# A change to a kernel

A Trainium2 kernel in raw Bass for eight cores. Each change is traced through the code before it is run; then its result is given, and at the end why.

## The inputs

From the reference program:

~~~python
kernel_name = 'mk_seq_postln_d1_jaxref_r8_d8bcbc'
_drawn_inputs = setup_inputs
def setup_inputs(seed: int=0):
    np.random.seed(seed)
    _w = jnp.asarray
    def _L0_attn_setup():
        import jax, jax.numpy as jnp
        import numpy as np
        NUM_HEADS = 16
        key = jax.random.key(seed)
        ks = jax.random.split(key, 5)
        B, S, D = (2, 256, 128)
        q = jax.random.normal(ks[0], (B, S, D), dtype=jnp.float32)
        k = jax.random.normal(ks[1], (B, S, D), dtype=jnp.float32)
        v = jax.random.normal(ks[2], (B, S, D), dtype=jnp.float32)
        in_w = jax.random.normal(ks[3], (3 * D, D), dtype=jnp.float32) * 0.02
        qkv_bias = jnp.zeros((3 * D,), dtype=jnp.float32)
        out_w = jax.random.normal(ks[4], (D, D), dtype=jnp.float32) * 0.02
        out_b = jnp.zeros((D,), dtype=jnp.float32)
        return {'q': q, 'k': k, 'v': v, 'in_w': in_w, 'qkv_bias': qkv_bias, 'out_w': out_w, 'out_b': out_b}
    _L0_attn_in = _L0_attn_setup()
    def _L0_ffn_setup():
        import jax, jax.numpy as jnp
        import numpy as np
        DIM = 128
        HIDDEN = 384
        SCALE = 1.0 / 127.0
        def _dequant(w_int, dtype):
            return w_int.astype(dtype) * jnp.asarray(SCALE, dtype)
        key = jax.random.key(seed)
        k_x, k_g, k_u, k_d = jax.random.split(key, 4)
        x = jax.random.normal(k_x, (4, 256, DIM), dtype=jnp.float32)
        w_gate = jax.random.randint(k_g, (HIDDEN, DIM), -127, 128, dtype=jnp.int32)
        w_up = jax.random.randint(k_u, (HIDDEN, DIM), -127, 128, dtype=jnp.int32)
        w_down = jax.random.randint(k_d, (DIM, HIDDEN), -127, 128, dtype=jnp.int32)
        return {'x': x, 'w_gate': w_gate, 'w_up': w_up, 'w_down': w_down}
    _L0_ffn_in = _L0_ffn_setup()
    _d = {'L0_attn_q': _L0_attn_in['q'], 'L0_attn_k': _L0_attn_in['k'], 'L0_attn_v': _L0_attn_in['v'], 'L0_attn_in_w': _L0_attn_in['in_w'], 'L0_attn_qkv_bias': _L0_attn_in['qkv_bias'], 'L0_attn_out_w': _L0_attn_in['out_w'], 'L0_attn_out_b': _L0_attn_in['out_b'], 'L0_ffn_w_gate': _L0_ffn_in['w_gate'], 'L0_ffn_w_up': _L0_ffn_in['w_up'], 'L0_ffn_w_down': _L0_ffn_in['w_down']}
    _x0 = _d['L0_attn_q']
    _d['L0_attn_q'] = jax.random.normal(jax.random.fold_in(jax.random.key(seed), 1), (8, 512, 128), dtype=_x0.dtype)
    del _x0
    return _d
def setup_inputs(seed=0):
    import zlib
    import numpy as np
    out = dict(_drawn_inputs(seed))
    spreads = {'L0_attn_qkv_bias': (0.0, 0.1), 'L0_attn_out_b': (0.0, 0.1)}
    factors = {'L0_attn_in_w': 8.0}
    for name, (base, spread) in spreads.items():
        noise = np.random.default_rng([zlib.crc32(name.encode()), seed]).standard_normal(out[name].shape)
        drawn = base * np.exp(spread * noise) if base else spread * noise
        out[name] = jnp.asarray(drawn.astype(out[name].dtype))
    for name, factor in factors.items():
        out[name] = (out[name] * factor).astype(out[name].dtype)
    return out
~~~

## The kernel

This version passes the check below. Parts that the changes do not touch are left out, as marked.

~~~python
from contextlib import ExitStack
import numpy as np
import concourse.bass as bass
from concourse import mybir
from concourse.bass_utils import run_bass_kernel_spmd
ALU = mybir.AluOpType
ACT = mybir.ActivationFunctionType
AX = mybir.AxisListType
F32 = mybir.dt.float32
BF16 = mybir.dt.bfloat16
I32 = mybir.dt.int32
NCORES = 8
P = 128
S = 512
D = 128
H = 16
HD = D // H
HID = 384
C = HID // P
J = 4
G = H // J
HALVES = 2
HALF = S // HALVES
NT = HALF // P
KT = S // P
UNITS = HALVES * G
TILES = NT * J
PAIRS = H // 2
SLOTS = 8
# ... lines 30 to 45 stand in the diff
EPS = 1e-5
# ... lines 47 to 60 stand in the diff
    out_rows = out.rearrange("(h t p) d -> h p t d", h=HALVES, p=P)
    with ExitStack() as ctx:
        def sb(name, shape, dt=F32):
            return ctx.enter_context(nc.sbuf_tensor(name, shape, dt))
        def sem(name):
            return ctx.enter_context(nc.semaphore(name))
# ... lines 67 to 79 stand in the diff
        k_stack = sb("k_stack", [P, PAIRS, S], BF16)
        warm = sb("warm", [P, S], BF16)
        primer = sb("primer", [P, 5])
        v_rows = sb("v_rows", [P, KT, P])
        v_ones = sb("v_ones", [P, G, KT, J, OROWS])
        neg_max = sb("neg_max", [P, 2, 2, TILES // 2])
        ident_bf = sb("ident_bf", [P, P], BF16)
# ... lines 87 to 94 left out
        xT_biased = sb("xT_biased", [P, HALF])
        y1_sum = sb("y1_sum", [P, NT, P])
        x1, result = (sb(name, [P, HALVES, NT, P]) for name in ("x1", "result"))
        norm1, norm2 = ([sb(f"{name}{k}", [P, HALVES, NT, *width]) for name, width in
                         (("stats", (6,)), ("mean_var", (2,)), ("rstd", ()), ("var_eps", ()))] for k in (1, 2))
        x1T = sb("x1T", [P, HALVES, HALF])
        silu, hidden = (sb(name, [P, C, HALF]) for name in ("silu", "hidden"))
        last_silu, last_hidden = (sb(name, [P, NT, HID]) for name in ("last_silu", "last_hidden"))
        ps_a = ctx.enter_context(nc.psum_tensor("ps_a", [P, BANKS, S], F32))
        ps_b = ctx.enter_context(nc.psum_tensor("ps_b", [P, BANKS, S], F32))
# ... lines 105 to 111 stand in the diff
        q_made, k_made, v_made = sem("q_made"), sem("k_made"), sem("v_made")
        q_first, k_first = sem("q_first"), sem("k_first")
        q_rested, k_rested = sem("q_rested"), sem("k_rested")
        q_second, k_second = sem("q_second"), sem("k_second")
# ... lines 116 to 123 stand in the diff
        v_kept, v_filled = sem("v_kept"), sem("v_filled")
        w_scaled, x_bias_added = sem("w_scaled"), sem("x_bias_added")
        a_scored, a_reduced = sem("a_scored"), sem("a_reduced")
        max_split, shift_turned, shift_kept = sem("max_split"), sem("shift_turned"), sem("shift_kept")
        ident_made, spread_set = sem("ident_made"), sem("spread_set")
        b_scored, exp_done, pv_done = sem("b_scored"), sem("exp_done"), sem("pv_done")
        o_kept, o_turned, recip_made, o_rows_made = sem("o_kept"), sem("o_turned"), sem("recip_made"), sem("o_rows_made")
        rows_turned, rows_kept, out_made = sem("rows_turned"), sem("rows_kept"), sem("out_made")
        stats1, stats2, mv1, mv2 = sem("stats1"), sem("stats2"), sem("mv1"), sem("mv2")
        var1, var2, rstd1, rstd2 = sem("var1"), sem("var2"), sem("rstd1"), sem("rstd2")
        rows_biased, y1_added = sem("rows_biased"), sem("y1_added")
        std2 = sem("std2")
        last_kept = sem("last_kept")
        x1_made, x1T_made, x1T_kept = sem("x1_made"), sem("x1T_made"), sem("x1T_kept")
        gate_made, up_made, silu_done = sem("gate_made"), sem("up_made"), sem("silu_done")
        last_gates, last_ups, last_silu_done = sem("last_gates"), sem("last_ups"), sem("last_silu_done")
        last_hidden_done, last_down = sem("last_hidden_done"), sem("last_down")
        hidden_done, down_made = sem("hidden_done"), sem("down_made")
        result_made, last_result_made, stored = sem("result_made"), sem("last_result_made"), sem("stored")
# ... lines 143 to 147 left out
        def b_bank(m):
            if m in A_BANKS:
                return ps_a[:, A_BANKS[m], :]
            return ps_b[:, (m if m < WIDE_FROM + BANKS else m - WIDE_FROM - BANKS - len(A_BANKS)) % BANKS, :]
        def b_bank_free(m):
            if m in A_BANKS:
                return a_reduced, UNITS * TILES - BANKS + A_BANKS[m]
# ... lines 155 to 160 stand in the diff
            return min(UNITS * TILES, LEAD + m + min(m, GROWTH))
        block = ctx.enter_context(nc.Block())
# ... lines 163 to 194 stand in the diff
                fill_q(1, 2 * g)
                fill_q(1, 2 * g + 1)
                fill_shift(g + 2)
            fill_shift(2 * G - 2)
            fill_shift(2 * G - 1)
            sp.wait_ge(result_made, NT)
            sp.dma_start(out_rows[0], result[:, 0, :, :]).then_inc(stored, 16)
            for t in range(NT):
                sp.wait_ge(last_result_made, t + 1)
                sp.dma_start(out_rows[1][:, t, :], result[:, 1, t, :]).then_inc(stored, 16)
            sp.wait_ge(stored, 16 * (1 + NT))
        @block.tensor
        def _(pe):
            pe.wait_ge(warm_set, 1)
            def keep_warm_in(bank, count):
                for _ in range(count):
                    pe.matmul(bank, warm[:, 0:P], warm[:, :], start=True, stop=True)
            keep_warm_in(ps_a[:, 0, :], 8)
# ... lines 213 to 260 stand in the diff
                p, hh = head(g, j)
                rows = slice(HEAD_ROWS * hh, HEAD_ROWS * (hh + 1))
                if u in DIRECT:
                    if b < 2:
# ... lines 265 to 274 stand in the diff
                        last = pe.matmul(b_bank(m)[:, HALF * i:HALF * (i + 1)], k_stack[rows, p, k0:k0 + P],
                                         q_stack[rows, half, g, j // 2, :], start=True, stop=True)
                else:
                    t = kp
                    for kt in range(KT):
                        last = pe.matmul(b_bank(m)[:, P * kt:P * (kt + 1)], k_stack[rows, p, P * kt:P * (kt + 1)],
                                         q_stack[rows, half, g, j // 2, P * t:P * (t + 1)], start=True, stop=True)
                last.then_inc(b_scored, 1)
            def weigh_values(u, kt):
                half, g = place(u)
                kp, i = divmod(kt, 2)
                if i == 0:
                    pe.wait_ge(exp_done, TILES * u + J * (kp + 1))
# ... lines 288 to 294 stand in the diff
                    last = pe.matmul(ps_o[OROWS * j:OROWS * (j + 1), 0:HALF], v_ones[:, g, kt, j, :],
# ... lines 296 to 304 stand in the diff
                                         start=True, stop=True)
                else:
                    last = pe.matmul(ps_m[0:SHIFT_ROWS, 0:P], max_parts[:, u % 2, :, :, :]
                                     .rearrange("p h c n -> p (h c n)"), ident_bf[:, :], start=True, stop=True)
                last.then_inc(shift_turned, 1)
            def weigh_last(t):
                half, g = place(UNITS - 1)
                pe.wait_ge(exp_done, TILES * (UNITS - 1) + J * (t + 1))
                pe.wait_ge(*((last_kept, t) if t else (o_kept, UNITS - 1)))
                for kt in range(KT):
                    for j in range(J):
                        last = pe.matmul(ps_o[OROWS * j:OROWS * (j + 1), 0:P], v_ones[:, g, kt, j, :],
                                         probs[:, (UNITS - 1) % 2, t, j, P * kt:P * (kt + 1)],
                                         start=(kt == 0), stop=(kt == KT - 1))
                last.then_inc(pv_done, 1)
            def turn_outputs(u, free):
                pe.wait_ge(o_kept, u + 1)
                pe.wait_ge(*free)
                for t in range(NT):
                    last = pe.transpose(ps_m[:, t * P:(t + 1) * P], o_raw[:, u % 2, t * P:(t + 1) * P], ident)
                last.then_inc(o_turned, 1)
            def turn_last(t, free):
                pe.wait_ge(last_kept, t + 1)
                pe.wait_ge(*free)
                pe.transpose(ps_m[:, t * P:(t + 1) * P], o_raw[:, (UNITS - 1) % 2, t * P:(t + 1) * P], ident
                             ).then_inc(o_turned, 1)
            def turn_last_rows(t):
                pe.wait_ge(o_rows_made, UNITS + t)
                pe.transpose(ps_m[:, t * P:(t + 1) * P], o_rows[:, 1, t, :], ident).then_inc(rows_turned, 1)
            def turn_rows(free):
                pe.wait_ge(o_rows_made, G)
                pe.wait_ge(*free)
                for t in range(NT):
                    last = pe.transpose(ps_m[:, t * P:(t + 1) * P], o_rows[:, 0, t, :], ident)
                last.then_inc(rows_turned, 1)
            def project_out():
                pe.wait_ge(rows_kept, 1)
                pe.wait_ge(a_reduced, UNITS * TILES)
                for t in range(NT):
                    last = pe.matmul(y1[0][t], oT[:, 0, t * P:(t + 1) * P], later[:, WO:WO + P], start=True, stop=True)
# ... lines 345 to 353 left out
            def turn_x1(free):
                pe.wait_ge(x1_made, NT)
                pe.wait_ge(*free)
                for t in range(NT):
                    last = pe.transpose(ps_m[:, t * P:(t + 1) * P], x1[:, 0, t, :], ident)
# ... lines 359 to 385 left out
            def down(t, c):
                pe.wait_ge(hidden_done, c + 1)
                last = pe.matmul(y2[0][t], hidden[:, c, t * P:(t + 1) * P], w_ffn[:, 2, c * P:(c + 1) * P],
                                 start=False, stop=(c == C - 1))
                if (t, c) == (NT - 1, C - 1):
                    last.then_inc(down_made, 1)
# ... lines 392 to 394 left out
            def down_last(t, c):
                pe.wait_ge(last_hidden_done, t + 1)
                last = pe.matmul(y2[1][t], last_hidden[:, t, c * P:(c + 1) * P], w_ffn[:, 2, c * P:(c + 1) * P],
                                 start=False, stop=(c == C - 1))
                if c == C - 1:
# ... lines 400 to 414 stand in the diff
                    score_a(n)
                    if (m, i) == FIRST_SHIFT_AT:
                        turn_shift(1, (shift_filled[0], 2))
                if m == WIDE_FROM - 1:
# ... lines 419 to 425 stand in the diff
                        weigh_values(u - 1, kt)
                if s == SHIFT_AT and u >= 1:
                    turn_shift(u + 1, (shift_kept, 1) if u == 1 else (o_rows_made, u - 1))
# ... lines 429 to 501 left out
                down_last(1, c)
        @block.scalar
        def _(act):
# ... lines 505 to 537 stand in the diff
            def exponential(m):
                u, b = divmod(m, TILES)
                kp, j = divmod(b, J)
# ... lines 541 to 545 left out
            def keep_shift_rows(u, hh):
                half, g = place(u)
                row = HEAD_ROWS * hh
                act.wait_ge(shift_turned, u + 1)
                act.copy(q_stack[row:row + SHIFT_SLOTS, half, g, :, :].rearrange("c j s -> c (j s)"),
                         ps_m[row:row + SHIFT_SLOTS, :]).then_inc(shift_filled[u], 1)
            def keep_shift(u):
# ... lines 553 to 555 left out
                act.copy(shift_parts[:, u % 2, :], ps_m[0:SHIFT_ROWS, 0:P]).then_inc(shift_kept, 1)
            def keep_outputs(u):
# ... lines 558 to 560 left out
                act.copy(o_raw[:, u % 2, :], ps_o[:, 0:HALF]).then_inc(o_kept, 1)
            def keep_rows():
                act.wait_ge(rows_turned, 1)
                act.copy(oT[:, 0, :], ps_m[:, 0:HALF]).then_inc(rows_kept, 1)
            def gate_silu(c):
                act.wait_ge(up_made, c + 1)
                act.activation(silu[:, c, :], ffn_banks[c][:, 0:HALF], ACT.Silu).then_inc(silu_done, 1)
            def keep_x1T(t):
                act.wait_ge(x1T_made, 2 + t)
                cols = slice(P * t, P * (t + 1))
                act.copy(x1T[:, 1, cols], ps_m[:, cols]).then_inc(x1T_kept, 1)
# ... lines 572 to 582 stand in the diff
                    keep_outputs(u - 1)
                if (u, s) == (G + 1, 3):
                    keep_rows()
# ... lines 586 to 594 left out
            for t in range(NT):
                act.wait_ge(mv2, NT + t + 1)
                act.activation(norm2[3][:, 1, t:t + 1], norm2[1][:, 1, t, 1:2], ACT.Sqrt, bias=eps[:, 0:1]).then_inc(std2, 1)
        @block.vector
        def _(dve):
            dve.memset(warm[:, :].bitcast(F32), 0.0).then_inc(warm_set, 1)
            for parts, word in ((q_parts, 0.0), (k_parts, TWO_ONES)):
# ... lines 602 to 633 stand in the diff
                dve.wait_ge(a_scored, n + 1)
                at = NT * (j // 2) + t
                dve.tensor_reduce(neg_max[:, u % 2, j % 2, at:at + 1], ps_a[:, n % BANKS, :], AX.X, ALU.max,
                                  negate=True).then_inc(a_reduced, 1)
            def sums_inverse(u):
                dve.wait_ge(o_turned, u + 1)
                turned = ps_m[:, 0:HALF].rearrange("p (t j r) -> p t j r", t=NT, j=J)
                dve.reciprocal(recip[:, u % 2, :, :], turned[:, :, :, HD]).then_inc(recip_made, 1)
            def finish_heads(u):
                half, g = place(u)
                turned = ps_m[:, 0:HALF].rearrange("p (t j r) -> p t j r", t=NT, j=J)
                dve.wait_ge(recip_made, u + 1)
                dve.tensor_tensor(o_rows[:, half, :, J * HD * g:J * HD * (g + 1)]
                                  .rearrange("p t (j d) -> p t j d", j=J), turned[:, :, :, 0:HD],
                                  recip[:, u % 2, :, :].rearrange("p t (j o) -> p t j o", o=1)
                                  .to_broadcast([P, NT, J, HD]), ALU.mult).then_inc(o_rows_made, 1)
            def keep_shift(u):
                dve.wait_ge(shift_turned, u + 1)
                dve.wait_ge(shift_filled[u - 2], 16)
                dve.tensor_copy(shift_parts[:, u % 2, :], ps_m[0:SHIFT_ROWS, 0:P]).then_inc(shift_kept, 1)
            def keep_outputs(u):
                dve.wait_ge(pv_done, 2 * u + 2)
                dve.wait_ge(o_turned, u - 1)
                dve.tensor_copy(o_raw[:, u % 2, :], ps_o[:, 0:HALF]).then_inc(o_kept, 1)
            def keep_x1T():
                dve.wait_ge(x1T_made, 1)
                dve.tensor_copy(x1T[:, 0, :], ps_m[:, 0:HALF]).then_inc(x1T_kept, 1)
            def add_rows(t):
                dve.wait_ge(out_made, 1)
                dve.wait_ge(rows_biased, 1)
                dve.tensor_tensor(y1_sum[:, t, :], y1[0][t], x_rows_biased[:, t, :], ALU.add).then_inc(y1_added, 1)
# ... lines 665 to 670 left out
            def normalize(half, t, dst, y, norm, rstd_ready, done):
                _, mean_var, rstd, _ = norm
# ... lines 673 to 678 left out
            def keep_last(t):
                dve.wait_ge(pv_done, 2 * UNITS - 1 + t)
                dve.wait_ge(o_turned, UNITS - 2)
                dve.tensor_copy(o_raw[:, (UNITS - 1) % 2, t * P:(t + 1) * P], ps_o[:, 0:P]).then_inc(last_kept, 1)
            def last_sums_inverse(t):
                dve.wait_ge(o_turned, UNITS + t)
                turned = ps_m[:, t * P:(t + 1) * P].rearrange("p (j r) -> p j r", j=J)
                dve.reciprocal(recip[:, (UNITS - 1) % 2, t, :], turned[:, :, HD]).then_inc(recip_made, 1)
            def finish_last(t):
                turned = ps_m[:, t * P:(t + 1) * P].rearrange("p (j r) -> p j r", j=J)
                dve.wait_ge(recip_made, UNITS + t)
                dve.tensor_tensor(o_rows[:, 1, t, J * HD * (G - 1):J * HD * G].rearrange("p (j d) -> p j d", j=J),
                                  turned[:, :, 0:HD],
                                  recip[:, (UNITS - 1) % 2, t, :].rearrange("p (j o) -> p j o", o=1)
                                  .to_broadcast([P, J, HD]), ALU.mult).then_inc(o_rows_made, 1)
            def keep_rows(t):
                dve.wait_ge(rows_turned, 2 + t)
                cols = slice(t * P, (t + 1) * P)
                dve.tensor_copy(oT[:, 1, cols], ps_m[:, cols]).then_inc(rows_kept, 1)
            def hidden_product(c):
                dve.wait_ge(silu_done, c + 1)
                dve.tensor_tensor(hidden[:, c, :], silu[:, c, :], ffn_banks[c][:, HALF:2 * HALF], ALU.mult
                                  ).then_inc(hidden_done, 1)
            def last_product(t):
                dve.wait_ge(last_silu_done, t + 1)
                dve.wait_ge(last_ups, C * (t + 1))
                dve.tensor_tensor(last_hidden[:, t, :], last_silu[:, t, :], up_banks[t][:, 0:HID], ALU.mult
# ... lines 706 to 713 stand in the diff
                    sums_inverse(u - 1)
                for n in range(scored_by(m), scored_by(m + 1)):
                    maxima(n)
                if s == FINISH_AT and u >= 1:
                    finish_heads(u - 1)
            keep_shift(UNITS - 1)
# ... lines 720 to 773 left out
        @block.gpsimd
        def _(pool):
            pool.memset(v_ones[:, :, :, :, :], 1.0).then_inc(ones_set, 1)
# ... lines 777 to 801 stand in the diff
                    high, low = spread[:, :, :, 0], spread[:, :, :, 1]
                else:
                    high, low = max_parts[:, u % 2, :, 0, :], max_parts[:, u % 2, :, 1, :]
                pool.wait_ge(a_reduced, TILES * (u + 1))
                if u >= 2:
                    pool.wait_ge(shift_turned, u - 1)
                pool.tensor_copy(high, neg_max[:, u % 2, :, :]).then_inc(max_split, 1)
                pool.wait_ge(max_split, 2 * u + 1)
                pool.tensor_tensor(low, neg_max[:, u % 2, :, :], high, ALU.subtract).then_inc(max_split, 1)
            def inverse_deviation(half, t, norm, mv_done, var_ready, ready):
                _, mean_var, rstd, var_eps = norm
                pool.wait_ge(mv_done, NT * half + t + 1)
                pool.tensor_tensor(var_eps[:, half, t:t + 1], mean_var[:, half, t, 1:2], eps[:, 0:1], ALU.add
                                   ).then_inc(var_ready, 1)
                pool.wait_ge(var_ready, NT * half + t + 1)
                pool.tensor_tensor(rstd[:, half, t:t + 1], var_eps[:, half, t:t + 1], minus_half[:, 0:1], ALU.pow
# ... lines 818 to 824 stand in the diff
                    inverse_deviation(half, t, norm1, mv1, var1, rstd1)
            for t in range(NT):
                inverse_deviation(0, t, norm2, mv2, var2, rstd2)
    return nc
def kernel(L0_attn_q, L0_attn_k, L0_attn_v, L0_attn_in_w, L0_attn_qkv_bias, L0_attn_out_w, L0_attn_out_b,
# ... lines 830 to 853 stand in the diff
                    [x[c, 0:HALF].reshape(NT, P, D).transpose(1, 0, 2), bias_row], axis=1))} for c in range(NCORES)]
    res = run_bass_kernel_spmd(build_program(), in_maps, core_ids=list(range(NCORES)))
    return np.stack([res.results[c]["out"] for c in range(NCORES)])
~~~

## The check

Each version is built for the chip and then run in the instruction-level simulator with its race detector on. The run must end, and the outputs must be finite and agree with the reference within bounds. A version can fail by a data race, a semaphore race, a deadlock, NaN or inf, wrong values, a read of memory that it has not written, or a refusal by the build. The simulator fills memory that was never written with NaN and refuses most reads of bytes that still belong to an earlier tile.

## Change 1, to the kernel above

~~~diff
--- before.py
+++ after.py
@@ -30,16 +30,14 @@
 SHIFT_SLOTS = 2
 WIDE_FROM = (UNITS - 2) * TILES
 A_BANKS = {WIDE_FROM + 3: 1, WIDE_FROM + 4: 2}
-Q_PART, K_PART = (0, 0, 0, 1, 1, 2), (0, 1, 2, 0, 1, 0)
 Q_SLOT, K_SLOT = (2, 5, 7), (2, 3, 4)
-PARTS = 3
 HEAD_ROWS = HD * SLOTS
 SHIFT_ROWS = 2 * TILES
 OROWS = 32
 BANKS = 3
-LEAD, GROWTH = 11, 6
+LEAD, GROWTH = 16, 2
 DIRECT = (0,)
-SPREAD_AT, FILL, FILL_STEPS = 9, 1, (2, 2, 2, 1, 1, 1, 1)
+SPREAD_AT, FILL_STEPS, VALUE_STEPS = 12, (0, 0, 0, 1, 1, 1, 1), (2, 2)
 FIRST_SHIFT_AT = (3, 1)
 SHIFT_AT, KEEP_SHIFT_AT, LAST_SHIFT_AT = 2, 1, 1
 KEEP_AT, TURN_AT, FINISH_AT = 3, 6, 7
@@ -47,14 +45,14 @@
 WEIGHT_SCALE = 1.0 / 127.0
 SCORE_SCALE = 1.0 / float(HD) ** 0.5
 TWO_ONES = float(np.uint32(0x3F803F80).view(np.float32))
-WQ, WK, BIAS_Q, BIAS_K, ONES, FIRST = 0, P, 2 * P, 2 * P + 1, 2 * P + 2, 2 * P + 3
+DIRECT_UNITS = 2
+WQ, WK, BIAS_Q, BIAS_K, MASK, FIRST = 0, P, 2 * P, 2 * P + 1, 2 * P + 2, 2 * P + 2 + 2 * DIRECT_UNITS
 WV, WO, V_BIAS, IDENT, O_BIAS, LATER = 0, P, 2 * P, 3 * P, 4 * P, 4 * P + 1
 def build_program():
     nc = bass.Bass("TRN2", target_bir_lowering=False)
     first_in = nc.dram_tensor("first_in", [P, FIRST], F32, kind="ExternalInput").ap()
     xT_in = nc.dram_tensor("xT_in", [P, S], F32, kind="ExternalInput").ap()
     later_in = nc.dram_tensor("later_in", [P, LATER], F32, kind="ExternalInput").ap()
-    pick_in = nc.dram_tensor("pick_in", [P, 2, 2, PARTS, P], BF16, kind="ExternalInput").ap()
     rows_in = nc.dram_tensor("rows_in", [P, NT + 1, P], F32, kind="ExternalInput").ap()
     ffn_in = nc.dram_tensor("ffn_in", [P, 3, HID], I32, kind="ExternalInput").ap()
     out = nc.dram_tensor("out", [S, D], F32, kind="ExternalOutput").ap()
@@ -67,13 +65,14 @@
         first = sb("first", [P, FIRST])
         xT = sb("xT", [P, S])
         later = sb("later", [P, LATER])
-        pick = sb("pick", [P, 2, 2, PARTS, P], BF16)
         w_int = sb("w_int", [P, 3, HID], I32)
         w_ffn = sb("w_ffn", [P, 3, HID])
         eps = sb("eps", [P, NT])
         minus_half = sb("minus_half", [P, NT])
         x_rows = sb("x_rows", [P, NT + 1, P])
         x_rows_biased = sb("x_rows_biased", [P, NT, P])
+        q_full, k_full = sb("q_full", [P, S]), sb("k_full", [P, S])
+        q_masked = sb("q_masked", [P, DIRECT_UNITS, 2, HALF])
         q_rest, k_rest = sb("q_rest", [P, S]), sb("k_rest", [P, S])
         q_parts, k_parts = sb("q_parts", [P, SLOTS, S], BF16), sb("k_parts", [P, SLOTS, S], BF16)
         q_stack = sb("q_stack", [P, HALVES, G, 2, HALF], BF16)
@@ -105,7 +104,7 @@
         ps_o = ctx.enter_context(nc.psum_tensor("ps_o", [P, S], F32))
         ps_m = ctx.enter_context(nc.psum_tensor("ps_m", [P, S], F32))
         first_loaded, xT_loaded, later_loaded = sem("first_loaded"), sem("xT_loaded"), sem("later_loaded")
-        pick_loaded, rows_loaded = sem("pick_loaded"), sem("rows_loaded")
+        rows_loaded = sem("rows_loaded")
         ffn_loaded = sem("ffn_loaded")
         warm_set = sem("warm_set")
         slots_set, ones_set, const_set = sem("slots_set"), sem("ones_set"), sem("const_set")
@@ -116,8 +115,8 @@
         q_split, k_split = sem("q_split"), sem("k_split")
         q_late_split, q_late_repeated = sem("q_late_split"), sem("q_late_repeated")
         q_repeated, k_repeated = sem("q_repeated"), sem("k_repeated")
-        q_picked, k_picked = sem("q_picked"), sem("k_picked")
-        q_stacked, k_stacked = sem("q_stacked"), [sem(f"k_stacked{p}") for p in range(2)]
+        q_kept, k_kept = sem("q_kept"), sem("k_kept")
+        masked = [[sem(f"masked{u}_{hh}") for hh in range(2)] for u in range(DIRECT_UNITS)]
         q_filled = [[sem(f"q_filled{half}_{p}") for p in range(PAIRS)] for half in range(HALVES)]
         k_filled = [sem(f"k_filled{p}") for p in range(PAIRS)]
         shift_filled = [sem(f"shift_filled{u}") for u in range(UNITS)]
@@ -155,6 +154,9 @@
             return exp_done, m - BANKS + 1 - (len(A_BANKS) if WIDE_FROM + BANKS < m < WIDE_FROM + 2 * BANKS + len(A_BANKS) else 0)
         def place(u):
             return divmod(u, G)
+        def pair_rows(p):
+            start = HALF // 4 * (p % 2) + 2 * HD * (p // 2)
+            return slice(start, start + 2 * HD)
         def head(g, j):
             return (J * g + j) // 2, j % 2
         def scored_by(m):
@@ -163,32 +165,37 @@
         @block.sync
         def _(sp):
             sp.dma_start(first[:, :], first_in).then_inc(first_loaded, 16)
-            sp.dma_start(pick[:, :, :, :, :], pick_in).then_inc(pick_loaded, 16)
             sp.dma_start(later[:, :], later_in).then_inc(later_loaded, 16)
             sp.dma_start(w_int[:, :, :], ffn_in).then_inc(ffn_loaded, 16)
             sp.dma_start(x_rows[:, :, :], rows_in).then_inc(rows_loaded, 16)
             def fill_q(half, p):
                 sp.dma_start(q_stack[:, half, p // 2, p % 2, :],
-                             q_parts[2 * HD * p:2 * HD * (p + 1), :, HALF * half:HALF * (half + 1)]
+                             q_parts[pair_rows(p), :, HALF * half:HALF * (half + 1)]
                              ).then_inc(q_filled[half][p], 16)
             def fill_k(p):
-                sp.dma_start(k_stack[:, p, :], k_parts[2 * HD * p:2 * HD * (p + 1), :, :]).then_inc(k_filled[p], 16)
+                sp.dma_start(k_stack[:, p, :], k_parts[pair_rows(p), :, :]).then_inc(k_filled[p], 16)
             def fill_shift(u):
                 half, g = place(u)
                 sp.wait_ge(shift_kept, u)
                 sp.dma_start(q_stack[0:P:HEAD_ROWS // 2, half, g, :, :].rearrange("c j s -> c (j s)"),
                              shift_parts[:, u % 2, :]).then_inc(shift_filled[u], 16)
             sp.wait_ge(slots_set, 2)
-            for p in range(2, PAIRS):
-                if p == 2:
-                    sp.wait_ge(k_repeated, 2)
-                    sp.wait_ge(k_split, 2)
+            sp.wait_ge(q_repeated, 2)
+            sp.wait_ge(q_split, 1)
+            fill_q(0, 0)
+            fill_q(0, 1)
+            sp.wait_ge(k_repeated, 2)
+            sp.wait_ge(k_split, 2)
+            fill_k(0)
+            fill_k(1)
+            for p in (4, 5, 2, 3, 6):
                 fill_k(p)
-                if p == 2:
-                    sp.wait_ge(q_repeated, 2)
-                    sp.wait_ge(q_split, 1)
                 fill_q(0, p)
+            for p in (2, 3):
+                sp.wait_ge(q_filled[0][p], 16)
             fill_shift(1)
+            fill_k(7)
+            fill_q(0, 7)
             sp.wait_ge(q_late_repeated, 2)
             sp.wait_ge(q_late_split, 1)
             for g in range(G):
@@ -213,48 +220,40 @@
             pe.wait_ge(first_loaded, 16)
             pe.wait_ge(xT_loaded, 16)
             cols = [slice(HALF * n, HALF * (n + 1)) for n in range(2)]
+            pe.matmul(ps_b[:, 2, 0:HALF], first[:, WQ:WQ + P], xT[:, cols[0]], start=True, stop=True).then_inc(q_made, 1)
             for n in range(2):
                 pe.matmul(ps_b[:, n, 0:HALF], first[:, WK:WK + P], xT[:, cols[n]], start=True, stop=True
                           ).then_inc(k_made, 1)
-            for n, bank in enumerate((ps_b[:, 2, :], ps_o)):
-                pe.matmul(bank[:, 0:HALF], first[:, WQ:WQ + P], xT[:, cols[n]], start=True, stop=True
-                          ).then_inc(q_made, 1)
-            pe.wait_ge(pick_loaded, 16)
-            for part, ready in enumerate((k_first, k_second, k_split)):
-                pe.wait_ge(ready, 2)
-                for p in range(2):
-                    last = pe.matmul(ps_a[:, 2 * p, :], pick[:, 1, p, part, :], k_parts[:, K_SLOT[part], :],
-                                     start=(part == 0), stop=(part == PARTS - 1))
-            last.then_inc(k_picked, 1)
-            for ready in (q_first, q_second, q_split):
-                pe.wait_ge(ready, 1)
-            for p in range(2):
-                for part in range(PARTS):
-                    last = pe.matmul(ps_a[:, 1, cols[p]], pick[:, 0, p, part, :],
-                                     q_parts[:, Q_SLOT[part], cols[0]],
-                                     start=(part == 0), stop=(part == PARTS - 1))
-            last.then_inc(q_picked, 1)
-            pe.wait_ge(later_loaded, 16)
-            for t in range(KT):
-                last = pe.matmul(ps_m[:, t * P:(t + 1) * P], xT[:, t * P:(t + 1) * P], later[:, WV:WV + P],
-                                 start=True, stop=True)
-            last.then_inc(v_made, 1)
+            pe.matmul(ps_o[:, 0:HALF], first[:, WQ:WQ + P], xT[:, cols[1]], start=True, stop=True).then_inc(q_made, 1)
+            def project_values(t):
+                pe.wait_ge(later_loaded, 16)
+                if t == 0:
+                    pe.wait_ge(q_kept, 2)
+                pe.matmul(ps_o[:, t * P:(t + 1) * P], xT[:, t * P:(t + 1) * P], later[:, WV:WV + P], start=True, stop=True
+                          ).then_inc(v_made, 1)
             def score_a(n):
                 u, a = divmod(n, TILES)
                 (half, g), (t, j) = place(u), divmod(a, J)
                 p, hh = head(g, j)
                 rows = slice(HEAD_ROWS * hh, HEAD_ROWS * (hh + 1))
-                if n < BANKS:
-                    pe.wait_ge(k_stacked[p], 1)
-                    pe.wait_ge(q_stacked, 1)
-                elif u > 0 and t == 0 and j % 2 == 0:
+                if u < DIRECT_UNITS:
+                    if t == 0 and j < 2:
+                        pe.wait_ge(masked[u][hh], 1)
+                    if n == 0:
+                        pe.wait_ge(k_kept, 2)
+                elif t == 0 and j % 2 == 0:
                     pe.wait_ge(q_filled[half][p], 16)
                     if half == 0:
                         pe.wait_ge(k_filled[p], 16)
                 if n >= BANKS:
                     pe.wait_ge(a_reduced, n - BANKS + 1)
-                pe.matmul(ps_a[:, n % BANKS, :], q_stack[rows, half, g, j // 2, P * t:P * (t + 1)],
-                          k_stack[rows, p, :], start=True, stop=True).then_inc(a_scored, 1)
+                if u < DIRECT_UNITS:
+                    rows = slice(HEAD_ROWS * (j // 2), HEAD_ROWS * (j // 2 + 1))
+                    pe.matmul(ps_a[:, n % BANKS, :], q_masked[rows, u, hh, P * t:P * (t + 1)], k_full[rows, :],
+                              start=True, stop=True).then_inc(a_scored, 1)
+                else:
+                    pe.matmul(ps_a[:, n % BANKS, :], q_stack[rows, half, g, j // 2, P * t:P * (t + 1)],
+                              k_stack[rows, p, :], start=True, stop=True).then_inc(a_scored, 1)
             def score_b(m):
                 u, b = divmod(m, TILES)
                 (half, g), (kp, j) = place(u), divmod(b, J)
@@ -265,10 +264,12 @@
                         pe.wait_ge(shift_filled[u], hh + 1)
                 elif b == 0:
                     pe.wait_ge(shift_filled[u], 16)
+                if u < DIRECT_UNITS and b in (0, 2):
+                    pe.wait_ge(k_filled[p], 16)
                 if m >= BANKS:
                     pe.wait_ge(*b_bank_free(m))
                 else:
-                    pe.wait_ge(*((k_rested, 1), (k_rested, 2), (q_rested, 1))[m])
+                    pe.wait_ge(*((k_kept, 1), (k_kept, 2), (q_kept, 1))[m])
                 if u < UNITS - 1:
                     for i in range(2):
                         k0 = P * (2 * kp + i)
@@ -288,7 +289,7 @@
                 if kt == 0:
                     pe.wait_ge(v_filled, g + 1)
                     if u == 0:
-                        pe.wait_ge(q_rested, 2)
+                        pe.wait_ge(v_kept, 1)
                     else:
                         pe.wait_ge(o_kept, u)
                 for j in range(J):
@@ -296,9 +297,10 @@
                                      probs[:, u % 2, kp, j, HALF * i:HALF * (i + 1)], start=(kt == 0), stop=(kt == KT - 1))
                 if i == 1:
                     last.then_inc(pv_done, 1)
-            def turn_shift(u, free):
+            def turn_shift(u, free=None):
                 pe.wait_ge(max_split, 2 * u + 2)
-                pe.wait_ge(*free)
+                if free:
+                    pe.wait_ge(*free)
                 if u in DIRECT:
                     for n in range(TILES // 2):
                         last = pe.matmul(ps_m[:, P * n:P * (n + 1)], max_spread[:, n, :], ident_bf[:, :],
@@ -400,15 +402,9 @@
                     last.then_inc(last_down, 1)
             for n in range(LEAD):
                 score_a(n)
-                if n == 0:
-                    pe.wait_ge(q_rested, 1)
-                if n < LEAD - 1:
-                    keep_warm_in(ps_b[:, BANKS - 1, :], 1 if n else 2)
                 if n == SPREAD_AT:
                     pe.wait_ge(ident_made, 1)
-                    turn_shift(0, (v_kept, 1))
-            keep_warm_in(ps_b[:, BANKS - 1, :], FILL)
-            pe.wait_ge(q_rested, 2)
+                    turn_shift(0)
             for m in range(WIDE_FROM):
                 u, s = divmod(m, TILES)
                 for i, n in enumerate(range(scored_by(m), scored_by(m + 1))):
@@ -419,7 +415,11 @@
                     for kt in (0, 1):
                         weigh_values(u, kt)
                 score_b(m)
-                if m < len(FILL_STEPS):
+                if m < len(VALUE_STEPS):
+                    for t in range(sum(VALUE_STEPS[:m]), sum(VALUE_STEPS[:m + 1])):
+                        project_values(t)
+                if m < len(FILL_STEPS) and FILL_STEPS[m]:
+                    pe.wait_ge(v_kept, 1)
                     keep_warm_in(ps_o[:, :], FILL_STEPS[m])
                 if s == 0 and u >= 1:
                     for kt in (0, 1):
@@ -505,33 +505,47 @@
             act.dma_start(xT[:, :], xT_in).then_inc(xT_loaded, 16)
             act.wait_ge(warm_set, 1)
             act.activation(primer[:, 4:5], warm[:, 0:1], ACT.Exp)
-            def first_part(made, n, dst, bank, bias, done):
-                act.wait_ge(made, n + 1)
-                act.activation(dst, bank[:, 0:HALF], ACT.Identity, bias=bias).then_inc(done, 1)
+            def keep_q(n, bank):
+                act.wait_ge(q_made, n + 1)
+                act.activation(q_full[:, cols[n]], bank[:, 0:HALF], ACT.Identity, bias=bias_q).then_inc(q_kept, 1)
+            def first_part(kept, n, full, parts, done):
+                act.wait_ge(kept, n + 1)
+                act.copy(parts[:, 2, cols[n]], full[:, cols[n]]).then_inc(done, 1)
             def second_part(rested, n, dst, src, done):
                 act.wait_ge(rested, n + 1)
                 act.copy(dst, src).then_inc(done, 1)
+            def mask_q(u, hh):
+                act.mul(q_masked[:, u, hh, :], q_full[:, cols[0]], first[:, MASK + 2 * u + hh:MASK + 2 * u + hh + 1]
+                        ).then_inc(masked[u][hh], 1)
             cols = [slice(HALF * n, HALF * (n + 1)) for n in range(2)]
-            bias_q, bias_k = first[:, BIAS_Q:BIAS_Q + 1], first[:, BIAS_K:BIAS_K + 1]
+            bias_q = first[:, BIAS_Q:BIAS_Q + 1]
+            keep_q(0, ps_b[:, 2, :])
+            first_part(q_kept, 0, q_full, q_parts, q_first)
+            mask_q(0, 1)
             for n in range(2):
-                first_part(k_made, n, k_parts[:, K_SLOT[0], cols[n]], ps_b[:, n, :], bias_k, k_first)
-            first_part(q_made, 0, q_parts[:, Q_SLOT[0], cols[0]], ps_b[:, 2, :], bias_q, q_first)
-            for n in range(2):
-                second_part(k_rested, n, k_parts[:, K_SLOT[1], cols[n]], k_rest[:, cols[n]], k_second)
+                first_part(k_kept, n, k_full, k_parts, k_first)
+            second_part(k_rested, 0, k_parts[:, K_SLOT[1], cols[0]], k_rest[:, cols[0]], k_second)
             second_part(q_rested, 0, q_parts[:, Q_SLOT[1], cols[0]], q_rest[:, cols[0]], q_second)
-            first_part(q_made, 1, q_parts[:, Q_SLOT[0], cols[1]], ps_o, bias_q, q_first)
-            act.wait_ge(k_picked, 1)
-            act.activation(k_stack[:, 0, :], ps_a[:, 0, :], ACT.Identity, bias=first[:, ONES:ONES + 1]
-                           ).then_inc(k_stacked[0], 1)
-            act.wait_ge(q_picked, 1)
-            act.copy(q_stack[:, 0, 0, :, :].rearrange("p j s -> p (j s)"), ps_a[:, 1, :]).then_inc(q_stacked, 1)
-            act.wait_ge(v_made, 1)
-            act.copy(v_rows[:, :, :].rearrange("p t n -> p (t n)"), ps_m[:, :]).then_inc(v_kept, 1)
-            second_part(q_rested, 1, q_parts[:, Q_SLOT[1], cols[1]], q_rest[:, cols[1]], q_second)
-            act.copy(q_parts[:, 3:5, cols[1]], q_parts[:, 2:3, cols[1]].to_broadcast([P, 2, HALF])
-                     ).then_inc(q_late_repeated, 1)
-            act.wait_ge(q_second, 2)
-            act.copy(q_parts[:, 6, cols[1]], q_parts[:, 5, cols[1]]).then_inc(q_late_repeated, 1)
+            second_part(k_rested, 1, k_parts[:, K_SLOT[1], cols[1]], k_rest[:, cols[1]], k_second)
+            act.copy(q_parts[:, 3:5, cols[0]], q_parts[:, 2:3, cols[0]].to_broadcast([P, 2, HALF])).then_inc(q_repeated, 1)
+            act.wait_ge(q_second, 1)
+            act.copy(q_parts[:, 6, cols[0]], q_parts[:, 5, cols[0]]).then_inc(q_repeated, 1)
+            act.copy(k_parts[:, 5:8:2, :], k_parts[:, 2:3, :].to_broadcast([P, 2, S])).then_inc(k_repeated, 1)
+            act.wait_ge(k_second, 2)
+            act.copy(k_parts[:, 6, :], k_parts[:, 3, :]).then_inc(k_repeated, 1)
+            for hh in range(2):
+                mask_q(1, hh)
+            keep_q(1, ps_o)
+            first_part(q_kept, 1, q_full, q_parts, q_first)
+            def keep_values():
+                act.wait_ge(v_made, KT)
+                act.copy(v_rows[:, :, :].rearrange("p t n -> p (t n)"), ps_o[:, :]).then_inc(v_kept, 1)
+            def repeat_late_q():
+                second_part(q_rested, 1, q_parts[:, Q_SLOT[1], cols[1]], q_rest[:, cols[1]], q_second)
+                act.copy(q_parts[:, 3:5, cols[1]], q_parts[:, 2:3, cols[1]].to_broadcast([P, 2, HALF])
+                         ).then_inc(q_late_repeated, 1)
+                act.wait_ge(q_second, 2)
+                act.copy(q_parts[:, 6, cols[1]], q_parts[:, 5, cols[1]]).then_inc(q_late_repeated, 1)
             act.wait_ge(ffn_loaded, 16)
             for w, scale in enumerate((WEIGHT_SCALE, WEIGHT_SCALE, WEIGHT_SCALE)):
                 act.mul(w_ffn[:, w, :], w_int[:, w, :], scale).then_inc(w_scaled, 1)
@@ -572,11 +586,17 @@
             def last_gate_silu(t):
                 act.wait_ge(last_gates, C * (t + 1))
                 act.activation(last_silu[:, t, :], gate_banks[t][:, 0:HID], ACT.Silu).then_inc(last_silu_done, 1)
+            for p in range(2):
+                act.wait_ge(q_filled[0][p], 16)
             for hh in range(2):
                 keep_shift_rows(0, hh)
             for m in range(UNITS * TILES):
                 u, s = divmod(m, TILES)
                 exponential(m)
+                if m + 1 == len(VALUE_STEPS):
+                    keep_values()
+                if m == KEEP_AT:
+                    repeat_late_q()
                 if s == KEEP_SHIFT_AT and u <= G + 1:
                     keep_shift(u + 1)
                 if s == KEEP_AT and 1 <= u <= G + 1:
@@ -602,32 +622,17 @@
                 dve.memset(parts[:, 0:SHIFT_SLOTS, :].rearrange("p c s -> p (c s)").bitcast(F32), word
                            ).then_inc(slots_set, 1)
             cols = [slice(HALF * n, HALF * (n + 1)) for n in range(2)]
-            bias_q, bias_k = first[:, BIAS_Q:BIAS_Q + 1], first[:, BIAS_K:BIAS_K + 1]
-            def rest(part_made, n, rest_of, bank, bias, parts, done):
-                dve.wait_ge(part_made, n + 1)
-                dve.scalar_tensor_tensor(out=rest_of[:, cols[n]], in0=bank[:, 0:HALF], scalar=bias,
-                                         in1=parts[:, 2, cols[n]], op0=ALU.add, op1=ALU.subtract).then_inc(done, 1)
-            def third_part(rested, second_made, n, rest_of, second, third, done):
-                dve.wait_ge(rested, n + 1)
-                dve.wait_ge(second_made, n + 1)
-                dve.tensor_tensor(third[:, cols[n]], rest_of[:, cols[n]], second[:, cols[n]], ALU.subtract
-                                  ).then_inc(done, 1)
-            def repeat(parts, to, part, columns, done):
-                dve.tensor_copy(parts[:, to, columns], parts[:, part:part + 1, columns]
-                                .to_broadcast(parts[:, to, columns].shape)).then_inc(done, 1)
+            bias_k = first[:, BIAS_K:BIAS_K + 1]
+            dve.wait_ge(q_kept, 1)
+            dve.tensor_scalar(q_masked[:, 0, 0, :], q_full[:, cols[0]], first[:, MASK:MASK + 1], None, ALU.mult
+                              ).then_inc(masked[0][0], 1)
             for n in range(2):
-                rest(k_first, n, k_rest, ps_b[:, n, :], bias_k, k_parts, k_rested)
-            rest(q_first, 0, q_rest, ps_b[:, 2, :], bias_q, q_parts, q_rested)
+                dve.wait_ge(k_made, n + 1)
+                dve.tensor_scalar(k_full[:, cols[n]], ps_b[:, n, 0:HALF], bias_k, None, ALU.add).then_inc(k_kept, 1)
             for n in range(2):
-                third_part(k_rested, k_second, n, k_rest, k_parts[:, K_SLOT[1], :], k_parts[:, K_SLOT[2], :], k_split)
-            third_part(q_rested, q_second, 0, q_rest, q_parts[:, Q_SLOT[1], :], q_parts[:, Q_SLOT[2], :], q_split)
-            repeat(k_parts, slice(5, 8, 2), 2, slice(0, S), k_repeated)
-            repeat(k_parts, slice(6, 7), 3, slice(0, S), k_repeated)
-            dve.wait_ge(k_picked, 1)
-            dve.tensor_scalar(k_stack[:, 1, :], ps_a[:, 2, :], first[:, ONES:ONES + 1], None, ALU.add
-                              ).then_inc(k_stacked[1], 1)
-            repeat(q_parts, slice(3, 5), 2, cols[0], q_repeated)
-            repeat(q_parts, slice(6, 7), 5, cols[0], q_repeated)
+                dve.wait_ge(k_first, n + 1)
+                dve.tensor_tensor(k_rest[:, cols[n]], k_full[:, cols[n]], k_parts[:, 2, cols[n]], ALU.subtract
+                                  ).then_inc(k_rested, 1)
             def maxima(n):
                 u, a = divmod(n, TILES)
                 t, j = divmod(a, J)
@@ -706,8 +711,6 @@
                                   ).then_inc(last_hidden_done, 1)
             for n in range(LEAD):
                 maxima(n)
-                if n == 0:
-                    rest(q_first, 1, q_rest, ps_o, bias_q, q_parts, q_rested)
             for m in range(WIDE_FROM):
                 u, s = divmod(m, TILES)
                 if s == FINISH_AT and u >= 1:
@@ -777,25 +780,21 @@
             pool.memset(minus_half[:, :], -0.5).then_inc(const_set, 1)
             pool.memset(eps[:, :], EPS).then_inc(const_set, 1)
             pool.memset(max_spread[:, :, :].rearrange("p n r -> p (n r)").bitcast(F32), 0.0).then_inc(spread_set, 1)
-            pool.wait_ge(q_rested, 2)
-            pool.wait_ge(q_second, 2)
-            pool.tensor_tensor(q_parts[:, Q_SLOT[2], HALF:2 * HALF], q_rest[:, HALF:2 * HALF], q_parts[:, Q_SLOT[1], HALF:2 * HALF],
-                               ALU.subtract).then_inc(q_late_split, 1)
+            cols = [slice(HALF * n, HALF * (n + 1)) for n in range(2)]
+            def rest_of_q(n):
+                pool.wait_ge(q_first, n + 1)
+                pool.tensor_tensor(q_rest[:, cols[n]], q_full[:, cols[n]], q_parts[:, 2, cols[n]], ALU.subtract
+                                   ).then_inc(q_rested, 1)
+            def third_part(second_made, n, rest, parts, slots, done):
+                pool.wait_ge(second_made, n + 1)
+                pool.tensor_tensor(parts[:, slots[2], cols[n]], rest[:, cols[n]], parts[:, slots[1], cols[n]], ALU.subtract
+                                   ).then_inc(done, 1)
+            rest_of_q(0)
+            third_part(k_second, 0, k_rest, k_parts, K_SLOT, k_split)
+            third_part(q_second, 0, q_rest, q_parts, Q_SLOT, q_split)
+            third_part(k_second, 1, k_rest, k_parts, K_SLOT, k_split)
             pool.wait_ge(later_loaded, 16)
             pool.tensor_copy(ident_bf[:, :], ident).then_inc(ident_made, 1)
-            pool.wait_ge(v_kept, 1)
-            pool.wait_ge(ones_set, 1)
-            for g in range(G):
-                cols = slice(J * HD * g, J * HD * (g + 1))
-                bias = later[:, V_BIAS:V_BIAS + P][:, cols].rearrange("p (o j d) -> p o j d", o=1, j=J)
-                pool.tensor_tensor(v_ones[:, g, :, :, 0:HD], v_rows[:, :, cols].rearrange("p t (j d) -> p t j d", j=J),
-                                   bias.to_broadcast([P, KT, J, HD]), ALU.add).then_inc(v_filled, 1)
-            pool.wait_ge(xT_loaded, 16)
-            pool.tensor_scalar(xT_biased[:, :], xT[:, HALF:2 * HALF], later[:, O_BIAS:O_BIAS + 1], 1.0, ALU.add, ALU.mult
-                               ).then_inc(x_bias_added, 1)
-            pool.wait_ge(rows_loaded, 16)
-            pool.tensor_tensor(x_rows_biased[:, :, :], x_rows[:, 0:NT, :],
-                               x_rows[:, NT:NT + 1, :].to_broadcast([P, NT, P]), ALU.add).then_inc(rows_biased, 1)
             def split_maxima(u):
                 if u in DIRECT:
                     spread = max_spread[:, :, :].rearrange("p n (h r) -> p h n r", h=2)
@@ -818,7 +817,24 @@
                                    ).then_inc(ready, 1)
             pool.wait_ge(const_set, 2)
             pool.wait_ge(spread_set, 1)
-            for u in range(UNITS):
+            split_maxima(0)
+            rest_of_q(1)
+            third_part(q_second, 1, q_rest, q_parts, Q_SLOT, q_late_split)
+            split_maxima(1)
+            pool.wait_ge(v_kept, 1)
+            pool.wait_ge(ones_set, 1)
+            for g in range(G):
+                head_cols = slice(J * HD * g, J * HD * (g + 1))
+                bias = later[:, V_BIAS:V_BIAS + P][:, head_cols].rearrange("p (o j d) -> p o j d", o=1, j=J)
+                pool.tensor_tensor(v_ones[:, g, :, :, 0:HD], v_rows[:, :, head_cols].rearrange("p t (j d) -> p t j d", j=J),
+                                   bias.to_broadcast([P, KT, J, HD]), ALU.add).then_inc(v_filled, 1)
+            pool.wait_ge(xT_loaded, 16)
+            pool.tensor_scalar(xT_biased[:, :], xT[:, HALF:2 * HALF], later[:, O_BIAS:O_BIAS + 1], 1.0, ALU.add, ALU.mult
+                               ).then_inc(x_bias_added, 1)
+            pool.wait_ge(rows_loaded, 16)
+            pool.tensor_tensor(x_rows_biased[:, :, :], x_rows[:, 0:NT, :],
+                               x_rows[:, NT:NT + 1, :].to_broadcast([P, NT, P]), ALU.add).then_inc(rows_biased, 1)
+            for u in range(2, UNITS):
                 split_maxima(u)
             for half in range(HALVES):
                 for t in range(NT):
@@ -830,24 +846,20 @@
            L0_ffn_w_gate, L0_ffn_w_up, L0_ffn_w_down):
     x = np.asarray(L0_attn_q)
     in_w, qkv_bias = np.asarray(L0_attn_in_w), np.asarray(L0_attn_qkv_bias)
-    ones = np.zeros((2, HD, SLOTS), np.float32)
-    ones[:, :, 0:SHIFT_SLOTS] = 1.0
-    pick = np.zeros((H, HD, 2, 2, PARTS, 2, HD, SLOTS), mybir.dt.np(BF16))
-    for p in range(2):
+    order = np.arange(D).reshape(G, 2, 2 * HD).transpose(1, 0, 2).reshape(D)
+    mask = np.zeros((2, G, 2, HD, DIRECT_UNITS, 2), np.float32)
+    for u in range(DIRECT_UNITS):
         for hh in range(2):
-            for d in range(HD):
-                for slot in range(SLOTS - SHIFT_SLOTS):
-                    for w, part in enumerate((Q_PART[slot], K_PART[slot])):
-                        pick[2 * p + hh, d, w, p, part, hh, d, SHIFT_SLOTS + slot] = 1.0
-    first = np.concatenate([in_w[0:D].T, in_w[D:2 * D].T, qkv_bias[0:D, None], qkv_bias[D:2 * D, None],
-                            ones.reshape(P, 1)], axis=1)
+            mask[:, u, hh, :, u, hh] = 1.0
+    first = np.concatenate([in_w[0:D][order].T, in_w[D:2 * D][order].T, qkv_bias[0:D][order][:, None],
+                            qkv_bias[D:2 * D][order][:, None], mask.reshape(P, 2 * DIRECT_UNITS)], axis=1)
     later = np.concatenate([
         in_w[2 * D:].T, np.asarray(L0_attn_out_w).T, np.broadcast_to(qkv_bias[2 * D:], (P, D)),
         np.eye(P, dtype=np.float32), np.asarray(L0_attn_out_b)[:, None]], axis=1)
     w_down = np.asarray(L0_ffn_w_down).T.reshape(C, P, D).transpose(1, 0, 2).reshape(P, HID)
     ffn = np.stack([np.asarray(L0_ffn_w_gate).T, np.asarray(L0_ffn_w_up).T, w_down], axis=1)
     shared = {"first_in": np.ascontiguousarray(first), "later_in": np.ascontiguousarray(later),
-              "ffn_in": np.ascontiguousarray(ffn), "pick_in": pick.reshape(P, 2, 2, PARTS, P)}
+              "ffn_in": np.ascontiguousarray(ffn)}
     bias_row = np.broadcast_to(np.asarray(L0_attn_out_b), (P, 1, D))
     in_maps = [{**shared, "xT_in": np.ascontiguousarray(x[c].T),
                 "rows_in": np.ascontiguousarray(np.concatenate(
~~~

### Trace

1. The diff, hunk by hunk.
- Constants: `LEAD, GROWTH` go from 11, 6 to 16, 2; `SPREAD_AT` 9 to 12; new `VALUE_STEPS`. `FIRST_SHIFT_AT = (3, 1)` is context and stays.
- `pick` and its DMA are removed. `first` gains four mask columns. New buffers are `q_full`, `k_full`, `q_masked`; new semaphores are `q_kept`, `k_kept`, `masked`.
- `pair_rows` selects source rows of `q_parts`/`k_parts`. The sync queue now fills pairs 0 and 1 too.
- PE: the first q projection goes first, `project_values` writes ps_o, and `score_a` uses fp32 masked operands for u < 2. Gates in `score_b` and `weigh_values` change, and `turn_shift` gets an optional `free`.
- ACT, DVE and Pool: the splitting work is redistributed, value copies move into the m loop, and the Pool block order changes.
- Host: `order` permutes the q/k rows and `mask` replaces `pick`.

2. Row permutation. `np.arange(D).reshape(G, 2, 2 * HD).transpose(1, 0, 2)` puts old row 32g+16b+r at 64b+16g+r. `pair_rows(p)` with p = 2g+b starts at `64 * (p % 2) + 16 * (p // 2)`, the same place. For p = 5 this is rows 96..111, holding old rows 80..95. The mask index `[:, u, hh, :, u, hh]` marks group u, sub-head hh, in both 64-row halves. `score_a` takes rows `HEAD_ROWS * (j // 2)`, which is the pair's half. The values agree.

3. Slots. q slots 2, 3, 4 hold part 0, 5 and 6 part 1, and 7 part 2. For k, 2, 5, 7 hold part 0, 3 and 6 part 1, and 4 part 2. `k_parts[:, 5:8:2, :]` copies slot 2 to slots 5 and 7. These are the six products of the removed `Q_PART`, `K_PART`.

4. Start-up dependencies. Does any reader come early? ACT writes `q_full` half 0 after `q_made` 1 and raises `q_kept` to 1. DVE then makes `masked[0][0]` and ACT makes `masked[0][1]`. DVE writes `k_full` and raises `k_kept`. `score_a(0)` waits for `masked[0][0]` and `k_kept` 2; n = 1 waits for `masked[0][1]`. ACT reads `k_full` after `k_kept`, DVE takes the rest after `k_first`, ACT copies after `k_rested`, and Pool subtracts after `k_second`. The q chain is ACT, Pool, ACT, Pool with a wait at each hop. Nothing is circular here.

5. PSUM reuse. ps_b banks 0, 1, 2 are released by `(k_kept, 1), (k_kept, 2), (q_kept, 1)`, which come from their readers. ps_o is rewritten by values only after `pe.wait_ge(q_kept, 2)`. Filler waits for `v_kept` from m = 3. `project_values` issues t = 0, 1 at m = 0 and t = 2, 3 at m = 1. ACT waits for `v_made` 4 after exponential 1, so that wait can be met. ps_m has no earlier user than `turn_shift(0)`, so dropping its `free` argument closes.

6. Pool order. `ident_made` precedes `split_maxima(0)`, which needs `a_reduced` 8. PE reaches n = 12 and waits for `ident_made` and `max_split` 2. DVE handles tiles 0..7 without needing that transpose, so this does not block. `shift_turned` becomes 1. `split_maxima(1)` needs `a_reduced` 16; PE continues through n = 15, so it is met.

7. The scoring schedule with the new constants, from `LEAD + m + min(m, GROWTH)`:
- scored_by(0) = 16, scored_by(1) = 18, scored_by(2) = 20, scored_by(3) = 21, scored_by(4) = 22, scored_by(5) = 23.
The PE loop does `enumerate(range(scored_by(m), scored_by(m + 1)))`. At m = 0 the tiles are 16, 17, at m = 1 they are 18, 19, and at m = 2 only 20. At m = 3 the range is 21..21, so i takes only the value 0. Does `if (m, i) == FIRST_SHIFT_AT` ever hold? The tuple is (3, 1), and i = 1 exists only for m = 0 and 1. With the old constants, scored_by(3) = 17 and scored_by(4) = 19 gave i = 0 and 1, so it held. Now the `turn_shift(1, (shift_filled[0], 2))` call is never emitted.

8. Is unit 1 transposed elsewhere? `turn_shift(0)` is in the lead loop. `if s == SHIFT_AT and u >= 1` calls `turn_shift(u + 1, ...)`, whose smallest unit is 2, at m = 10. No printed call before m = 10 gives the second `shift_turned` increment.

9. Who needs it? On ACT, `if s == KEEP_SHIFT_AT and u <= G + 1: keep_shift(u + 1)` calls `keep_shift(1)` at m = 1. The wait lines of that ACT function are left out, so the printed chain is checked without them. On the sync queue `fill_shift(1)` does `sp.wait_ge(shift_kept, 1)`, and `shift_filled[1]` follows. PE at m = 8 does `elif b == 0: pe.wait_ge(shift_filled[u], 16)` for u = 1, before m = 10.
- If ACT's copy waits for `shift_turned` 2, as the DVE twin's `dve.wait_ge(shift_turned, u + 1)` does, ACT halts after exponential 1 with `exp_done` at 2. PE at m = 5 needs `exp_done` 3 and halts. The second increment is behind it.
- Whatever ACT's hidden lines hold, DVE's `keep_shift(UNITS - 1)` waits for `shift_turned` 8. The transposes for units 0 and 2..7 supply 7.

10. Could a race or uninitialised read come before the stop? `neg_max` slot 0 is rewritten from tile 16, after PE has passed `max_split` 2, so it is ordered. Slot 1 would be rewritten from tile 24, issued at m = 6, past the stop at m = 5. `q_stack` shift rows of unit 0 are written after ACT's waits on `q_filled[0][0]` and `q_filled[0][1]`. Nothing earlier turned up.

11. Operands: `act.mul` takes a [P, 1] scale, which ScalarE accepts as a pointer operand. Pool touches only SBUF. The fp32 matmul has both operands on the same 64 rows and a 512-column, one-bank output. No refusal is seen.

12. Ranking: the missing `turn_shift(1)` is certain on every schedule, since it is a trace-time condition that cannot be true. ACT, sync and PE stop waiting on one another before unit 1's second-pass scores. The forecast is a deadlock.

Verdict before the run: it deadlocks (chance of passing: 3 in 100).

### Result

The version deadlocked.

~~~text
DeadlockException: Deadlock detected!
simulate(): machine quiescent with 5 timeline(s) still parked — deadlock:
  Core 0: ACT waits for PE, PE waits for ACT.
  Core 0: ACT is stuck at I-894 (EventSemaphore, just before kernel.py:570): shift_turned (Sem169) is 1 and must be >= 2. PE I-265 (Matmult, kernel.py:309) would add 1, but comes 52 instructions after I-213, where PE is stuck; 5 more instructions would add to it.
  Core 0: PE is stuck at I-213 (EventSemaphore, just before kernel.py:276): exp_done (Sem174) is 2 and must be >= 3. ACT I-897 (Activation, kernel.py:558) would add 1, but comes 3 instructions after I-894, where ACT is stuck; 61 more instructions would add to it.
  Core 0: PL is stuck at I-1416 (EventSemaphore, just before kernel.py:790): q_second (Sem116) is 1 and must be >= 2. ACT I-901 (TensorCopy, kernel.py:516) would add 1, but comes 7 instructions after I-894, where ACT is stuck.
  Core 0: SP is stuck at I-71 (EventSemaphore, just before kernel.py:180): shift_kept (Sem170) is 0 and must be >= 1. ACT I-895 (TensorCopy, kernel.py:570) would add 1, but comes 1 instruction after I-894, where ACT is stuck; 6 more instructions would add to it.
  Core 0: DVE is stuck at I-1186 (EventSemaphore, just before kernel.py:641): a_scored (Sem166) is 24 and must be >= 25. PE I-221 (Matmult, kernel.py:255) would add 1, but comes 8 instructions after I-213, where PE is stuck; 39 more instructions would add to it.
~~~

## Trying a fix

Step 7 found why ACT sees `shift_turned` 1 instead of 2: `FIRST_SHIFT_AT` is never matched. Pool is at `q_second` 1 and must see 2, inside `third_part(q_second, 1, ...)`, which stands before `split_maxima(1)`. ACT gives that count in `repeat_late_q()` at m = 3, after its `keep_shift(1)` at m = 1. An emitted `turn_shift(1)` would wait for `max_split` 4 from `split_maxima(1)`, so ACT, PE and Pool would still wait in a ring. The repair must emit the transpose and free its input. `(3, 0)` keeps the intended step m = 3. Swapping the two Pool calls keeps the new constants and ACT's order; `rest_of_q(1)` stays first, since ACT needs `q_rested` 2.

~~~diff
--- before.py
+++ after.py
@@ -39,5 +39,5 @@
 DIRECT = (0,)
 SPREAD_AT, FILL_STEPS, VALUE_STEPS = 12, (0, 0, 0, 1, 1, 1, 1), (2, 2)
-FIRST_SHIFT_AT = (3, 1)
+FIRST_SHIFT_AT = (3, 0)
 SHIFT_AT, KEEP_SHIFT_AT, LAST_SHIFT_AT = 2, 1, 1
 KEEP_AT, TURN_AT, FINISH_AT = 3, 6, 7
@@ -820,6 +820,6 @@
             split_maxima(0)
             rest_of_q(1)
+            split_maxima(1)
             third_part(q_second, 1, q_rest, q_parts, Q_SLOT, q_late_split)
-            split_maxima(1)
             pool.wait_ge(v_kept, 1)
             pool.wait_ge(ones_set, 1)
~~~

At m = 3 the range holds tile 21, so `turn_shift(1)` is emitted once. `split_maxima(1)` needs `a_reduced` 16, reached without ACT's loop, and `shift_filled[0]` reaches 2 before it. ACT then passes `keep_shift(1)` and later supplies `q_second` 2. Tile 24 rewrites `neg_max` slot 1 only from m = 6, after PE passed `max_split` 4. The remaining risk is a fault past m = 5 that the deadlock hid, perhaps in left-out lines; it looks modest. Chance of passing: 85 in 100.

The patched version passed the check.

The run confirms that the two edits together pass; neither was tested alone, and the patched version was not run on a chip. The message alone does not show a second cycle: in the failed run Pool is parked behind ACT, and no engine is stopped on an increment from Pool. That cycle is read from the code, and would close once `turn_shift(1)` is emitted with the old Pool order. The patch removes the cycle that ran and the one that would have followed. `LEAD, GROWTH = 16, 2` and the moved work stay. The swap gives up only the early place of `third_part(q_second, 1, ...)`: the late q split and its `q_late_split` now come after `split_maxima(1)` in Pool's queue.

## Why change 1 failed

One rule decides both faults: a wait whose increments are absent, or lie behind the waiter, never ends. The first fault is a call that is absent, and it stopped the run. The second, read from the code, is an increment placed behind a consumer of what it holds back.

Before the change neither could arise. With `LEAD, GROWTH = 11, 6` the range at m = 3 held tiles 17 and 18, so the pair (3, 1) occurred. ACT's second `q_second` increment stood ahead of its m loop, hence ahead of `keep_shift(1)`, and Pool's wait for it could be met. The change shortened that range and moved the increment into `repeat_late_q()`, while Pool kept the dependent subtraction ahead of `split_maxima(1)`.

The Trainium skill's "Debugging Trainium Hangs" names unsatisfiable waits as a cause of hangs, so a chip would hang too.

The trace in hindsight. Step 7 decided it: the condition (3, 1) cannot be met. The "Nothing is circular here" of step 4 holds for the start-up chain it follows; it does not follow the second half's q chain. Step 6 is incomplete: it checks only `a_reduced` 16 for `split_maxima(1)` and skips the wait in front of it, where Pool is parked. The patched version does not have that order. Step 9 leaned on ACT's left-out wait lines by analogy with the DVE twin, and the message confirms the wait for `shift_turned` 2. It also confirms step 9's predicted stop of PE and its total of 7 increments: 1 made, the named one and 5 more.

To carry over. When a change alters how many items a step's inner range holds, recount every trace-time condition keyed to a (step, index) pair. When work moves between in-order queues, check that nothing placed before a producer waits on an increment that sits behind that producer's consumers.
